# A change to a kernel

A Trainium2 kernel in raw Bass. Each change is traced through the code before it is run; then its result is given, and at the end why.

## The inputs

From the reference program:

~~~python
kernel_name = 'mk_hybrid_d1_jaxref_r8_a47c65'
~~~

The reference program's inputs, by name, type and shape:

~~~text
L0_attn_a_hidden_states: float32 [2, 512, 256]
L0_attn_a_w_qkv: float32 [768, 256]
L0_attn_a_b_qkv: float32 [768]
L0_attn_a_w_out: float32 [256, 256]
L0_attn_a_b_out: float32 [256]
L0_attn_b_q_kernel: float32 [16, 256, 128]
L0_attn_b_kv_kernel: float32 [2, 8, 256, 128]
L0_attn_b_out_kernel: float32 [16, 128, 256]
L0_attn_b_q_norm_scale: float32 [128]
L0_attn_b_k_norm_scale: float32 [128]
L0_ffn_wg_router: float32 [32, 256]
L0_ffn_w_gate: float32 [32, 256, 176]
L0_ffn_w_up: float32 [32, 256, 176]
L0_ffn_w_down: float32 [32, 176, 256]
L0_ffn_ws_gate: float32 [256, 352]
L0_ffn_ws_up: float32 [256, 352]
L0_ffn_ws_down: float32 [352, 256]
~~~

## The kernel

This version passes the check below. Parts that the changes do not touch are left out, as marked.

~~~python
from contextlib import ExitStack
import concourse.bass as bass
import numpy as np
from concourse import mybir
ALU = mybir.AluOpType
ACT = mybir.ActivationFunctionType
F32 = mybir.dt.float32
F32R = mybir.dt.float32r
BF16 = mybir.dt.bfloat16
I32 = mybir.dt.int32
U16 = mybir.dt.uint16
U32 = mybir.dt.uint32
X = mybir.AxisListType.X
P = 128
D = 256
DC = D // P
TOK = 1024
TILES = TOK // P
BATCHES = 2
BT = TILES // BATCHES
SEQ = BT * P
E = 32
TOP_K = 6
F_EXP = 176
F_SH = 352
CAP = 2 * (TOK * TOP_K // E)
SLOTS = E * CAP
ST = 2
MAIN = ST * P
assert CAP == MAIN + P
MOST_FULL = min(E, (TOK * TOP_K) // (MAIN + 1))
CLEARED = 16 * (SLOTS // P // (2 * TOP_K) + -(-E // (2 * TOP_K)))
ROUNDS = (MOST_FULL + 7) // 8
F_HALF = F_EXP // 2
GU = 2 * F_EXP
EW = DC * GU + 2 * D
SHT = (F_SH + P - 1) // P
SW = 3 * D
LOGITS, PICKS, PLACES, FULL = range(1, 5)
NOWHERE = 1.0e6
NQ = 16
NKV = 8
HD = 128
WINDOW = 128
QKV_B = (NQ + 2 * NKV) * HD
WB = QKV_B - 4 * HD
CH = 4
K_CHUNKS = NKV // CH
Q_CHUNKS = NQ // CH
CHUNKS = 2 * K_CHUNKS + Q_CHUNKS
T_ORDER = [2, 3, 0, 1, 4, 5]
PLACE = [0, 1, 2, 3, 2, 3]
T_STEP = [3, 4, 4, 5, 6, 7]
SCALE_B = 0.08838834764831845
EPS_LN = 1e-5
EPS_RMS = 1e-6
MASKED = -1e30
OVER = 21504
STEPS_RSQRT = 12
STEPS_A = 2 * BT + STEPS_RSQRT + 2 * BT
STEPS_B = 2 * BT + STEPS_RSQRT + BT * (2 * STEPS_RSQRT + 1) + 3 * NKV * BT
RSQRT_MAGIC = float(0x5F3759DF)
class Steps:
    def __init__(self, engine, sem, base=0):
        self.engine, self.sem, self.base, self.n = engine, sem, base, 0
    def did(self, instruction):
        self.n += 1
        return instruction.then_inc(self.sem, 1)
    def wait(self):
        self.engine.wait_ge(self.sem, self.base + self.n)
def program(nc, x_in, w_qkv_a, b_qkv_a, w_out_a, b_out_a, w_qkv_b, w_out_b, q_scale, k_scale, w_router,
            w_shared, w_gate_up, w_down, identity_in, before_in, rope_in, mask_in, slot_rows, expert_out, out):
    with ExitStack() as ctx:
        def sb(name, shape, dt=F32):
            return ctx.enter_context(nc.sbuf_tensor(name, shape, dt))
        def sem(name):
            return ctx.enter_context(nc.semaphore(name))
# ... lines 78 to 83 left out
        raw = sb("raw", [P, 2, EW])
# ... lines 85 to 87 left out
        before = sb("before", [P, 2, P], BF16)
# ... lines 89 to 105 left out
        def part(start, *shape):
            n = int(np.prod(shape))
            v = over[:, start:start + n]
            names = " ".join(f"d{k}" for k in range(len(shape)))
            if len(shape) > 1:
                v = v.rearrange(f"p ({names}) -> p {names}",
                                **{f"d{k}": s for k, s in enumerate(shape[:-1])})
            return v, start + n
# ... lines 114 to 160 left out
        bank = [ctx.enter_context(nc.psum_tensor(f"bank{k}", [P, 512], F32)) for k in range(8)]
# ... lines 162 to 171 left out
        def phase(prefix, names):
            return {n: sem(f"{prefix}_{n}") for n in names.split()}
# ... lines 174 to 182 left out
        def split(t, n):
            return t.rearrange("p (c n) -> p c n", c=n)
        def rsqrt_step(k, steps, value, eps, scale, n):
# ... lines 186 to 201 left out
            steps.did(op)
        def normalise(steps, first, ready, count=BT):
            tiles = [x_tok[:, bass.ds(first + i, 1), :].rearrange("p o d -> p (o d)") for i in range(count)]
            for i in range(count):
# ... lines 206 to 213 left out
            for i in range(count):
                nc.vector.tensor_scalar(xn[:, i, :], tiles[i], mean_var[:, i, 0:1], rstd[:, 0, i:i + 1],
                                        ALU.subtract, ALU.mult).then_inc(ready, 1)
        def transpose_batch(done):
            for c in range(DC):
                for i in range(BT):
                    last = nc.tensor.transpose(bank[c][:, i * P:(i + 1) * P], xn[:, i, c * P:(c + 1) * P],
                                               identity[:, :])
                last.then_inc(done, 1)
        def matmul3(out, hi, lo, rhs_hi, rhs_lo, start, stop):
            nc.tensor.matmul(out, hi, rhs_lo, start=start, stop=False)
            nc.tensor.matmul(out, lo, rhs_hi, start=False, stop=False)
            return nc.tensor.matmul(out, hi, rhs_hi, start=False, stop=stop)
        wa_hi = halves[:, 0, 0:DC * 3 * D].rearrange("p (c n) -> p c n", c=DC)
        wa_lo = halves[:, 1, 0:DC * 3 * D].rearrange("p (c n) -> p c n", c=DC)
        def wb(k, c, chunk):
            n = CH * HD
            if chunk == CHUNKS - 1:
                return (xT_hi, xT_lo)[k][:, c, SEQ:SEQ + n]
            return halves[:, k, c * WB + chunk * n:c * WB + (chunk + 1) * n]
        def places(n, start, *shape):
            size = int(np.prod(shape))
            return [halves[:, k, start:start + n * size].rearrange("p (k n) -> p k n", k=n) for k in range(2)], \
                start + n * size
        (wf_hi, wf_lo), at = places(2, 0, SW)
        (h_hi, h_lo), at = places(2, at, SEQ)
        (we_hi, we_lo), at = places(2, at, EW)
# ... lines 241 to 243 left out
        def shared_loads(sp, s):
            for j in range(SHT):
                if j >= 2:
                    sp.wait_ge(s["whi"], j - 1)
                    sp.wait_ge(s["wlo"], j - 1)
                sp.dma_start(raw[:, j % 2, 0:SW], w_shared[j]).then_inc((s["raw0"], s["raw1"])[j % 2], 16)
        def expert_traffic(sp, s):
            ins, outs = (s["in0"], s["in1"]), (s["out0"], s["out1"])
            rows_of, out_of = (t.rearrange("(e r) d -> e r d", r=CAP) for t in (slot_rows, expert_out))
            row_view, out_view = (t[:, 0:MAIN, :].rearrange("e (p m) d -> e p (m d)", m=ST)
                                  for t in (rows_of, out_of))
            def gate_up(e, par, early=False):
                if early:
                    sp.wait_ge(s["wlo"], e + 2)
                else:
                    sp.wait_ge(s["ewlo"], e - 1)
                sp.dma_start(raw[:, 1 - par, 0:DC * GU],
                             w_gate_up[bass.ds(e, 1)].rearrange("o p n -> p (o n)")) \
                    .then_inc((s["raw1"], s["raw0"])[par], 16)
            def down(e, par, early=False):
                if not early:
                    sp.wait_ge(s["edlo"], e - 1)
                sp.dma_start(raw[0:F_HALF, 1 - par, DC * GU:EW],
                             w_down[bass.ds(e, 1)].rearrange("o p n -> p (o n)")) \
                    .then_inc((s["dn0"], s["dn1"])[par], 16)
            def rows(e, par, early=False):
                if not early:
                    sp.wait_ge(s["t_mm"], e - 1)
                sp.dma_start(rows_in[:, par].rearrange("p m d -> p (m d)"),
                             row_view[bass.ds(e, 1)].rearrange("o p n -> p (o n)")).then_inc(ins[par], 16)
            def results(e, par):
                sp.wait_ge(s["copied"], ST * e + ST)
                sp.dma_start(out_view[bass.ds(e, 1)].rearrange("o p n -> p (o n)"),
                             rows_out[:, par].rearrange("p m d -> p (m d)")).then_inc(outs[par], 16)
            for e in range(2):
                gate_up(e, e, early=True)
                down(e, e, early=True)
            sp.wait_ge(s["sent"], 16 * TILES * TOP_K)
            for e in range(2):
                rows(e, e, early=True)
            for e in range(2):
                rows(e + 2, e)
                gate_up(e + 2, e)
                if e:
                    results(e - 1, 1 - e)
                down(e + 2, e)
            with sp.Fori(1, E // 2 - 1) as k:
                for par in range(2):
                    e = 2 * k + par
                    rows(e + 2, par)
                    gate_up(e + 2, par)
                    results(e - 1, 1 - par)
                    down(e + 2, par)
            results(E - 3, (E - 3) % 2)
            sp.wait_ge(s["routed"], FULL)
            count = sp.value_load(full_count[0:1, 0:1], min_val=1, max_val=MOST_FULL)
            def load_more(j, first=False):
                for done in (s["edlo"], s["t_mm"]):
                    sp.wait_ge(done, E - 1 if first else j + E)
                e = sp.value_load(full_ids[0:1, bass.ds(j, 1)], min_val=0, max_val=E - 1)
                sp.dma_start(raw[:, 1, 0:DC * GU],
                             w_gate_up[bass.ds(e, 1)].rearrange("o p n -> p (o n)")).then_inc(s["raw1"], 16)
                sp.dma_start(raw[0:F_HALF, 1, DC * GU:EW],
                             w_down[bass.ds(e, 1)].rearrange("o p n -> p (o n)")).then_inc(s["dn0"], 16)
                sp.dma_start(rows_in[:, 0, 0, :], rows_of[bass.ds(e, 1), MAIN:CAP, :]
                             .rearrange("o p d -> p (o d)")).then_inc(s["in0"], 16)
                return e
            load_more(0, first=True)
            for e in range(E - 2, E):
                results(e, e % 2)
            with sp.Fori(0, count) as j:
                e = sp.value_load(full_ids[0:1, bass.ds(j, 1)], min_val=0, max_val=E - 1)
                load_more(j + 1)
                sp.wait_ge(s["copied"], j + (ST * E + 1))
                sp.dma_start(out_of[bass.ds(e, 1), MAIN:CAP, :].rearrange("o p d -> p (o d)"),
                             rows_out[:, 0, 0, :]).then_inc(s["out0"], 16)
        @block.sync
        def _(sp):
            xv = x_in.rearrange("(b i p) d -> b p i d", b=BATCHES, p=P)
            for b in range(BATCHES):
                sp.dma_start(x_tok[:, b * BT:(b + 1) * BT, :], xv[b]).then_inc(x_loaded, 16)
            sp.dma_start(identity[:, :], identity_in).then_inc(const_loaded, 16)
            sp.dma_start(w_raw_a[:, :, :], w_qkv_a.rearrange("(c p) n -> p c n", p=P)).then_inc(wa_loaded, 16)
            sp.dma_start(b_qkv_sb[:, :], b_qkv_a).then_inc(wa_loaded, 16)
            sp.dma_start(w_out_a_sb[:, :, :], w_out_a.rearrange("(c p) n -> p c n", p=P)) \
# ... lines 329 to 389 left out
                def scores(q):
                    if q >= 2:
                        pe.wait_ge(a["exp"], BT * b + q - 1)
                    for c in range(DC):
                        last = nc.tensor.matmul(bank[q % 2][:, :], qkT[:, c, q * P:(q + 1) * P],
                                                qkT[:, DC + c, :], start=c == 0, stop=c == DC - 1)
                    last.then_inc(a["s_mm"], 1)
                def probs_transposed(q):
                    pe.wait_ge(a["p"], BT * b + q + 1)
                    if q >= 2:
                        pe.wait_ge(a["pt"], BT * b + q - 1)
                    for k in range(BT):
                        last = nc.tensor.transpose(bank[2 + q % 2][:, k * P:(k + 1) * P],
                                                   p_a[:, q % 2, k * P:(k + 1) * P], identity[:, :])
                    last.then_inc(a["pt_mm"], 1)
# ... lines 405 to 424 left out
        def ffn_pe(pe, s):
# ... lines 426 to 462 left out
            def down(j, h):
                u = 2 * j + h
                pe.wait_ge(s["hhi"], u + 1)
                pe.wait_ge(s["hlo"], u + 1)
                for m in range(DC):
                    w = slice(2 * D + m * P, 2 * D + (m + 1) * P)
                    last = matmul3(bank[2 * h + m][:, :], wf_hi[:, j % 2, w], wf_lo[:, j % 2, w],
                                   h_hi[:, h, :], h_lo[:, h, :], j == 0, j == SHT - 1)
                last.then_inc(s["d_mm"], 1)
# ... lines 472 to 485 left out
            for i in range(TILES):
# ... lines 487 to 493 left out
                if i % 2:
                    last.then_inc(s["yt_mm"], 1)
            def turn_rows(k, par, first=False):
                e = 2 * k + par
                pe.wait_ge((s["in0"], s["in1"])[par], 16 * k + 16)
                if first:
                    pe.wait_ge(s["x"], TILES // 2)
                else:
                    pe.wait_ge(s["tlo"], DC * e)
                for c in range(DC):
                    for m in range(ST):
                        last = nc.tensor.transpose(bank[c][:, m * P:(m + 1) * P],
                                                   rows_in[:, par, m, c * P:(c + 1) * P], identity[:, :])
                last.then_inc(s["t_mm"], 1)
            def gate_up(k, par, m, early):
                e = 2 * k + par
                u = ST * e + m
                v = ST * par + m
                if m == 0:
                    pe.wait_ge(s["whi"], e + SHT + 1)
                    pe.wait_ge(s["ewlo"], e + 1)
                    pe.wait_ge(s["tlo"], DC * e + DC)
                if not (early and v < 2):
# ... lines 517 to 522 left out
                last.then_inc(s["gu_mm"], 1)
            def turn_hidden(u, v, early=False):
                pe.wait_ge(s["h"], u + 1)
                if not (early and v < 2):
                    pe.wait_ge(s["htlo"], u - 1)
                for k in range(2):
                    last = nc.tensor.transpose(bank[4 + v % 2][0:F_HALF, k * P:(k + 1) * P],
                                               h_sb[:, v % 2, k * F_HALF:(k + 1) * F_HALF], identity[:, :])
                last.then_inc(s["ht_mm"], 1)
            def down_rows(e, par, m, u, v, early=False):
                if m == 0:
                    pe.wait_ge(s["dhi"], e + 1)
                    pe.wait_ge(s["edlo"], e + 1)
                pe.wait_ge(s["htlo"], u + 1)
                if not (early and v < 2):
                    pe.wait_ge(s["copied"], u - 1)
                for k in range(2):
                    h = slice(k * P, (k + 1) * P)
                    w = slice(DC * GU + k * D, DC * GU + (k + 1) * D)
                    last = matmul3(bank[6 + v % 2][:, 0:D], he_hi[0:F_HALF, v % 2, h], he_lo[0:F_HALF, v % 2, h],
                                   we_hi[0:F_HALF, par, w], we_lo[0:F_HALF, par, w], k == 0, k == 1)
                last.then_inc(s["dn_mm"], 1)
            def pair(k, early=False, end=False):
                for v in range(2 * ST):
                    par, m = v // ST, v % ST
                    u = 2 * ST * k + v
                    gate_up(k, par, m, early)
                    if m == 0 and not (end and par):
                        turn_rows(k + par, 1 - par)
                    if not (early and v < 1):
                        turn_hidden(u - 1, (v - 1) % (2 * ST), early)
                    if not (early and v < 2):
                        w = (v - 2) % (2 * ST)
                        down_rows((u - 2 - w % ST) // ST if early else 2 * k + (v - 2) // ST, w // ST, w % ST,
                                  u - 2, w, early)
# ... lines 558 to 567 left out
            with pe.Fori(0, count) as j:
                pe.wait_ge(s["in0"], 16 * j + 16 * (E // 2 + 1))
                pe.wait_ge(s["tlo"], DC * j + DC * E)
                for c in range(DC):
                    last = nc.tensor.transpose(bank[c][:, 0:P], rows_in[:, 0, 0, c * P:(c + 1) * P],
                                               identity[:, :])
                last.then_inc(s["t_mm"], 1)
                pe.wait_ge(s["whi"], j + (E + SHT + 1))
                pe.wait_ge(s["ewlo"], j + (E + 1))
                pe.wait_ge(s["tlo"], DC * j + DC * (E + 1))
                pe.wait_ge(s["h"], j + ST * E)
# ... lines 579 to 588 left out
                last.then_inc(s["ht_mm"], 1)
                pe.wait_ge(s["edlo"], j + (E + 1))
                pe.wait_ge(s["htlo"], j + (ST * E + 1))
                pe.wait_ge(s["copied"], j + ST * E)
                for k in range(2):
                    h, w = slice(k * P, (k + 1) * P), slice(DC * GU + k * D, DC * GU + (k + 1) * D)
                    last = matmul3(bank[6][:, 0:D], he_hi[0:F_HALF, 0, h], he_lo[0:F_HALF, 0, h],
                                   we_hi[0:F_HALF, 0, w], we_lo[0:F_HALF, 0, w], k == 0, k == 1)
                last.then_inc(s["dn_mm"], 1)
        def attention_b_pe(pe):
            pe.wait_ge(bb["whi"], 2 * DC)
            pe.wait_ge(bb["wlo"], 2 * DC)
            pe.wait_ge(wb_loaded, 32)
            with pe.Fori(0, BATCHES) as b:
# ... lines 603 to 606 left out
                def project(i, c):
                    n = CHUNKS * i + c
                    if n >= 2:
                        prev = CHUNKS * ((n - 2) // CHUNKS), (n - 2) % CHUNKS
                        if prev[1] < K_CHUNKS + Q_CHUNKS:
                            done = (K_CHUNKS + Q_CHUNKS) * (prev[0] // CHUNKS) + prev[1] + 1
                            pe.wait_ge(bb["sq"], (K_CHUNKS + Q_CHUNKS) * BT * b + done)
                            pe.wait_ge(bb["rotated"], (K_CHUNKS + Q_CHUNKS) * BT * b + done)
                        else:
                            pe.wait_ge(bb["v"], K_CHUNKS * BT * b + K_CHUNKS * (prev[0] // CHUNKS)
# ... lines 617 to 622 left out
                def transposed(i, m):
# ... lines 624 to 631 left out
                    for k in range(CH):
                        last = nc.tensor.transpose(bank[2][:, k * P:(k + 1) * P], roped[PLACE[c]][:, k, :],
                                                   identity[:, :])
                    last.then_inc(bb["t_mm"], 1)
                def scores(i, g):
                    n = NKV * i + g
# ... lines 638 to 648 left out
                def probs_transposed(i, g):
                    n = NKV * i + g
                    base = NKV * BT * b
                    pe.wait_ge(bb["p"], base + n + 1)
                    if n >= 1:
                        pe.wait_ge(bb["pt"], base + n)
                    for k in range(2) if i else (1,):
                        for h in range(2):
                            last = nc.tensor.transpose(bank[3][:, (2 * k + h) * P:(2 * k + h + 1) * P],
                                                       p_b[:, n % 2, h, k * P:(k + 1) * P], identity[:, :])
                    last.then_inc(bb["pt_mm"], 1)
# ... lines 660 to 672 left out
                def project_out(i, g):
                    pe.wait_ge(bb["e"], NKV * (BT * b + i) + g + 1)
                    if g == 0 and i:
                        pe.wait_ge(bb["x"], BT * b + i)
                    for h in range(2 * g, 2 * g + 2):
                        last = nc.tensor.matmul(bank[4][:, 0:D], encT[:, h, :], w_out_b_sb[:, h, :],
                                                start=h == 0, stop=h == NQ - 1)
                    last.then_inc(bb["o_mm"], 1)
# ... lines 681 to 706 left out
        def _(pe):
            attention_a_pe(pe)
            ffn_pe(pe, f[0])
            attention_b_pe(pe)
            ffn_pe(pe, f[1])
# ... lines 712 to 722 left out
                def exponentials(q):
                    act.wait_ge(a["max"], BT * b + q + 1)
                    if q >= 2:
                        act.wait_ge(a["pt_mm"], BT * b + q - 1)
                    nc.scalar.activation(p_a[:, q % 2, :], bank[q % 2][:, :], ACT.Exp, bias=nb[:, q, 0:1],
                                         scale=1.0 / 16.0, accum_out=lsum[:, q, 0:1]).then_inc(a["exp"], 1)
                def copy_probs(q):
                    act.wait_ge(a["pt_mm"], BT * b + q + 1)
                    nc.scalar.activation(pT_a[:, :, q * P:(q + 1) * P], split(bank[2 + q % 2][:, :], BT),
                                         ACT.Copy).then_inc(a["pt"], 1)
# ... lines 733 to 741 left out
        def ffn_act(act, s):
# ... lines 743 to 747 left out
            def shared_weights(j):
                act.wait_ge((s["raw0"], s["raw1"])[j % 2], 16 * (j // 2) + 16)
                if j >= 2:
                    act.wait_ge(s["d_mm"], 2 * (j - 1))
                nc.scalar.activation(wf_hi[:, j % 2, :], raw[:, j % 2, 0:SW], ACT.Copy).then_inc(s["whi"], 1)
# ... lines 753 to 772 left out
            def split_gate_up(k, par, early=False):
                act.wait_ge((s["raw1"], s["raw0"])[par], 16 * k + (32, 48)[par])
                if not early:
                    act.wait_ge(s["gu_mm"], ST * (2 * k + par) - ST)
                nc.scalar.activation(we_hi[:, par, 0:DC * GU], raw[:, 1 - par, 0:DC * GU], ACT.Copy) \
                    .then_inc(s["whi"], 1)
            def split_down(k, par, early=False):
                act.wait_ge((s["dn0"], s["dn1"])[par], 16 * k + 16)
                if not early:
                    act.wait_ge(s["dn_mm"], ST * (2 * k + par) - ST)
                nc.scalar.activation(we_hi[0:F_HALF, par, DC * GU:EW], raw[0:F_HALF, 1 - par, DC * GU:EW],
                                     ACT.Copy).then_inc(s["dhi"], 1)
            def split_rows(k, par, early=False):
                e = 2 * k + par
                act.wait_ge(s["t_mm"], e + 1)
                if not early:
                    act.wait_ge(s["gu_mm"], ST * e - ST)
                for c in range(DC):
                    nc.scalar.activation(xe_hi[:, par, c * MAIN:(c + 1) * MAIN], bank[c][:, 0:MAIN], ACT.Copy) \
                        .then_inc(s["thi"], 1)
            def silu(u, v, early=False):
                act.wait_ge(s["gu_mm"], u + 1)
                if not (early and v < 2):
                    act.wait_ge(s["h"], u - 1)
                nc.scalar.activation(gate_sb[:, v % 2, :], bank[2 + v % 2][:, 0:F_EXP], ACT.Silu) \
                    .then_inc(s["gate"], 1)
            def split_hidden(u, v, early=False):
                act.wait_ge(s["ht_mm"], u + 1)
                if not (early and v < 2):
                    act.wait_ge(s["dn_mm"], u - 1)
                nc.scalar.activation(he_hi[0:F_HALF, v % 2, :], bank[4 + v % 2][0:F_HALF, 0:2 * P], ACT.Copy) \
                    .then_inc(s["hthi"], 1)
            def copy_result(k, u, v, early=False):
                act.wait_ge(s["dn_mm"], u + 1)
                if v % ST == 0 and not early:
                    act.wait_ge((s["out0"], s["out1"])[v // ST], 16 * k)
                nc.scalar.activation(rows_out[:, v // ST, v % ST, :], bank[6 + v % 2][:, 0:D], ACT.Copy) \
                    .then_inc(s["copied"], 1)
            def pair(k, early=False, end=False, behind=0):
                for v in range(2 * ST):
                    par, m = v // ST, v % ST
                    u = 2 * ST * k + v
                    if m == 0 and not (end and par):
                        split_gate_up(k + par, 1 - par, early and par == 0)
                    silu(u, v, early)
                    if m == 0 and not (end and par):
                        split_rows(k + par, 1 - par, early and par == 0)
                    if not (early and v < 1):
                        split_hidden(u - 1, (v - 1) % (2 * ST), early)
                    if not (early and v < 2):
                        copy_result(k if v >= 2 else k - 1, u - 2, (v - 2) % (2 * ST), early or (behind and v < 2))
                    if m == 1 and not (end and par):
                        split_down(k + par, 1 - par, early and par == 0)
# ... lines 826 to 838 left out
            with act.Fori(0, count) as j:
                act.wait_ge(s["raw1"], 16 * j + 16 * (E // 2 + 2))
                nc.scalar.activation(we_hi[:, 0, 0:DC * GU], raw[:, 1, 0:DC * GU], ACT.Copy) \
                    .then_inc(s["whi"], 1)
                act.wait_ge(s["t_mm"], j + (E + 1))
                for c in range(DC):
                    nc.scalar.activation(xe_hi[:, 0, c * MAIN:c * MAIN + P], bank[c][:, 0:P], ACT.Copy) \
                        .then_inc(s["thi"], 1)
                act.wait_ge(s["dn0"], 16 * j + 16 * (E // 2 + 1))
                nc.scalar.activation(we_hi[0:F_HALF, 0, DC * GU:EW], raw[0:F_HALF, 1, DC * GU:EW], ACT.Copy) \
                    .then_inc(s["dhi"], 1)
                act.wait_ge(s["gu_mm"], j + (ST * E + 1))
                nc.scalar.activation(gate_sb[:, 0, :], bank[2][:, 0:F_EXP], ACT.Silu).then_inc(s["gate"], 1)
                act.wait_ge(s["ht_mm"], j + (ST * E + 1))
                nc.scalar.activation(he_hi[0:F_HALF, 0, :], bank[4][0:F_HALF, 0:2 * P], ACT.Copy) \
                    .then_inc(s["hthi"], 1)
                act.wait_ge(s["dn_mm"], j + (ST * E + 1))
                act.wait_ge(s["out0"], 16 * j + 16 * (E // 2))
                nc.scalar.activation(rows_out[:, 0, 0, :], bank[6][:, 0:D], ACT.Copy).then_inc(s["copied"], 1)
        def attention_b_act(act):
# ... lines 859 to 864 left out
            with act.Fori(0, BATCHES) as b:
# ... lines 866 to 868 left out
                def square(i, c):
                    act.wait_ge(bb["proj"], CHUNKS * (BT * b + i) + c + 1)
                    src = bank[c % 2][:, :]
                    if c < K_CHUNKS + Q_CHUNKS:
                        n = (K_CHUNKS + Q_CHUNKS) * i + c
                        if n >= 2:
                            act.wait_ge(bb["sum"], (K_CHUNKS + Q_CHUNKS) * BT * b + n - 1)
                        nc.scalar.activation(squares[:, c % 2, :], src, ACT.Square).then_inc(bb["sq"], 1)
                    else:
                        k = (c - K_CHUNKS - Q_CHUNKS) * CH * HD
                        nc.scalar.activation(v_b[:, i % 3, k:k + CH * HD], src, ACT.Copy).then_inc(bb["v"], 1)
                def copy_transposed(i, m):
                    c = T_ORDER[m]
                    act.wait_ge(bb["t_mm"], (K_CHUNKS + Q_CHUNKS) * (BT * b + i) + m + 1)
                    if c < K_CHUNKS:
                        dst = kT[:, i % 3, c * CH:(c + 1) * CH, :]
                    else:
                        dst = qT[:, i % 2, (c - K_CHUNKS) * CH:(c - K_CHUNKS + 1) * CH, :]
                    nc.scalar.activation(dst, split(bank[2][:, :], CH), ACT.Copy).then_inc(bb["t"], 1)
                def exponentials(i, g):
                    n = NKV * i + g
                    keys = slice(0 if i else P, 2 * P)
                    act.wait_ge(bb["max"], NKV * BT * b + n + 1)
                    if n >= 2:
                        act.wait_ge(bb["pt_mm"], NKV * BT * b + n - 1)
                    for h in range(2):
                        last = nc.scalar.activation(p_b[:, n % 2, h, keys], s_b[:, n % 2, h, keys], ACT.Exp,
                                                    bias=nb[:, n % 4, h:h + 1],
                                                    scale=rqs[:, i % 2, 2 * g + h:2 * g + h + 1],
                                                    accum_out=lsum[:, n % 4, h:h + 1])
                    last.then_inc(bb["exp"], 1)
                def copy_probs(i, g):
                    n = NKV * i + g
                    act.wait_ge(bb["pt_mm"], NKV * BT * b + n + 1)
                    if n >= 2:
                        act.wait_ge(bb["e_mm"], NKV * BT * b + n - 1)
                    k = slice(0 if i else 1, 2)
                    nc.scalar.activation(pT_b[:, n % 2, k, :], split(bank[3][:, :], 2)[:, k, :],
                                         ACT.Copy).then_inc(bb["pt"], 1)
                def copy_encoded(i, g):
                    act.wait_ge(bb["e_mm"], NKV * (BT * b + i) + g + 1)
                    if i:
                        act.wait_ge(bb["o_mm"], NKV * (BT * b + i - 1) + g + 1)
                    nc.scalar.activation(encT[:, 2 * g:2 * g + 2, :], split(bank[7][:, 0:D], 2),
                                         ACT.Copy).then_inc(bb["e"], 1)
# ... lines 914 to 935 left out
        def _(act):
            attention_a_act(act)
            ffn_act(act, f[0])
            attention_b_act(act)
            ffn_act(act, f[1])
        def spread(t, n):
            return t.unsqueeze(2).to_broadcast([P, t.shape[1], n])
        def attention_a_dve(dve):
            dve.wait_ge(a["whi"], 1)
            nc.vector.tensor_tensor(wa_lo, w_raw_a, wa_hi.bitcast(F32), ALU.subtract).then_inc(a["wlo"], 1)
            dve.wait_ge(x_loaded, 16 * BATCHES)
            with dve.Fori(0, BATCHES) as b:
                steps = Steps(dve, a["step"], b * STEPS_A)
                normalise(steps, BT * b, a["xn"])
                for c in range(DC):
                    dve.wait_ge(a["xhi"], DC * b + c + 1)
                    nc.vector.tensor_tensor(xT_lo[:, c, 0:SEQ], bank[c][:, :], xT_hi[:, c, 0:SEQ].bitcast(F32),
                                            ALU.subtract).then_inc(a["xlo"], 1)
                for k in range(2):
                    dve.wait_ge(a["v_mm"], 2 * b + k + 1)
                    nc.vector.tensor_copy(v_a[:, 2 * k:2 * k + 2, :], split(bank[6 + k][:, :], 2)) \
                        .then_inc(a["v"], 1)
                def maximum(q):
                    dve.wait_ge(a["s_mm"], BT * b + q + 1)
                    steps.did(nc.vector.reduce_max(mx[:, q, 0:1], bank[q % 2][:, :], axis=X))
                    steps.wait()
                    nc.vector.tensor_scalar(nb[:, q, 0:1], mx[:, q, 0:1], -1.0 / 16.0, None, ALU.mult) \
                        .then_inc(a["max"], 1)
                def probabilities(q):
                    dve.wait_ge(a["exp"], BT * b + q + 1)
                    steps.did(nc.vector.reciprocal(rl[:, q, 0:1], lsum[:, q, 0:1]))
                    steps.wait()
                    nc.vector.tensor_scalar(p_a[:, q % 2, :], p_a[:, q % 2, :], rl[:, q, 0:1], None, ALU.mult) \
                        .then_inc(a["p"], 1)
# ... lines 970 to 980 left out
        def add_experts(dve, s, steps, i, picks):
            dve.wait_ge((s["got0"], s["got1"])[i % 2], 16 * TOP_K * (i // 2 + 1))
            for k in range(TOP_K):
                op = nc.vector.scalar_tensor_tensor(x_tok[:, i, :], picks[:, k, :], slot_gate[:, i, k:k + 1],
                                                    x_tok[:, i, :], ALU.mult, ALU.add)
                if k < TOP_K - 1:
                    steps.did(op)
                    steps.wait()
            op.then_inc(s["x2"], 1)
        def ffn_dve(dve, s, x_ready, x_count, tiles, between=None):
# ... lines 991 to 993 left out
            for hb in range(BATCHES):
                for c in range(DC):
                    dve.wait_ge(s["xhi"], DC * hb + c + 1)
                    tok = slice(hb * SEQ, (hb + 1) * SEQ)
                    nc.vector.tensor_tensor(xT_lo[:, c, tok], bank[2 * hb + c][:, :],
                                            xT_hi[:, c, tok].bitcast(F32), ALU.subtract).then_inc(s["xlo"], 1)
            dve.wait_ge(s["route_mm"], 1)
            logits = split(bank[6][:, 0:TILES * E], TILES)
# ... lines 1002 to 1005 left out
            def shared_weights(j):
                dve.wait_ge(s["whi"], j + 1)
                nc.vector.tensor_tensor(wf_lo[:, j % 2, :], raw[:, j % 2, 0:SW],
                                        wf_hi[:, j % 2, :].bitcast(F32), ALU.subtract).then_inc(s["wlo"], 1)
            shared_weights(0)
            dve.wait_ge(s["exp"], 1)
# ... lines 1012 to 1097 left out
            for u in range(2 * SHT):
# ... lines 1099 to 1108 left out
                nc.vector.tensor_tensor(h_lo[:, h, :], hid[:, h, :], h_hi[:, h, :].bitcast(F32),
                                        ALU.subtract).then_inc(s["hlo"], 1)
                if h == 0 and 1 <= j < SHT - 1:
                    shared_weights(j + 1)
# ... lines 1113 to 1115 left out
                    .then_inc(s["y1"], 1)
            for k in range(TILES // 2):
                dve.wait_ge(s["yt_mm"], k + 1)
                xt = x_tok[:, 2 * k:2 * k + 2, :]
                nc.vector.tensor_tensor(xt, xt, split(bank[4 + k][:, :], 2), ALU.add).then_inc(s["x"], 1)
            def split_rows(k, par, early=False):
                e = 2 * k + par
                if not early:
                    dve.wait_ge(s["gu_mm"], ST * e - ST)
                for c in range(DC):
                    x = slice(c * MAIN, (c + 1) * MAIN)
                    dve.wait_ge(s["thi"], DC * e + c + 1)
                    nc.vector.tensor_tensor(xe_lo[:, par, x], bank[c][:, 0:MAIN], xe_hi[:, par, x].bitcast(F32),
                                            ALU.subtract).then_inc(s["tlo"], 1)
            def hidden(u, v, early=False):
                dve.wait_ge(s["gate"], u + 1)
                if not (early and v < 2):
                    dve.wait_ge(s["ht_mm"], u - 1)
                nc.vector.tensor_tensor(h_sb[:, v % 2, :], gate_sb[:, v % 2, :], bank[2 + v % 2][:, F_EXP:GU],
                                        ALU.mult).then_inc(s["h"], 1)
            def split_hidden(u, v, early=False):
                dve.wait_ge(s["hthi"], u + 1)
                if not (early and v < 2):
                    dve.wait_ge(s["dn_mm"], u - 1)
                nc.vector.tensor_tensor(he_lo[0:F_HALF, v % 2, :], bank[4 + v % 2][0:F_HALF, 0:2 * P],
                                        he_hi[0:F_HALF, v % 2, :].bitcast(F32), ALU.subtract) \
                    .then_inc(s["htlo"], 1)
            def pair(k, early=False, end=False):
                for v in range(2 * ST):
                    par, m = v // ST, v % ST
                    u = 2 * ST * k + v
                    hidden(u, v, early)
                    if m == 0 and not (end and par):
                        split_rows(k + par, 1 - par, early and par == 0)
                    if not (early and v < 1):
                        split_hidden(u - 1, (v - 1) % (2 * ST), early)
            split_rows(0, 0, early=True)
            pair(0, early=True)
            with dve.Fori(1, E // 2 - 1) as k:
                pair(k)
            pair(E // 2 - 1, end=True)
            split_hidden(ST * E - 1, 2 * ST - 1)
            count = dve.value_load(full_count[0:1, 0:1], min_val=1, max_val=MOST_FULL)
            with dve.Fori(0, count) as j:
                for c in range(DC):
                    x = slice(c * MAIN, c * MAIN + P)
                    dve.wait_ge(s["thi"], DC * j + (DC * E + c + 1))
                    nc.vector.tensor_tensor(xe_lo[:, 0, x], bank[c][:, 0:P], xe_hi[:, 0, x].bitcast(F32),
                                            ALU.subtract).then_inc(s["tlo"], 1)
                dve.wait_ge(s["gate"], j + (ST * E + 1))
                nc.vector.tensor_tensor(h_sb[:, 0, :], gate_sb[:, 0, :], bank[2][:, F_EXP:GU], ALU.mult) \
                    .then_inc(s["h"], 1)
                dve.wait_ge(s["hthi"], j + (ST * E + 1))
                nc.vector.tensor_tensor(he_lo[0:F_HALF, 0, :], bank[4][0:F_HALF, 0:2 * P],
                                        he_hi[0:F_HALF, 0, :].bitcast(F32), ALU.subtract) \
                    .then_inc(s["htlo"], 1)
            steps.wait()
            for i in range(tiles):
                add_experts(dve, s, steps, i, picks[:, i % 2])
                if between and i < DC:
                    between(i)
        def split_weights_b(c):
            w_raw = split(w_raw_b, DC)
            nc.vector.wait_ge(bb["whi"], 2 * c + 2)
            part_hi = halves[:, 0, c * WB:(c + 1) * WB]
            nc.vector.tensor_tensor(halves[:, 1, c * WB:(c + 1) * WB], w_raw[:, c, 0:WB],
                                    part_hi.bitcast(F32), ALU.subtract).then_inc(bb["wlo"], 1)
            nc.vector.tensor_tensor(wb(1, c, CHUNKS - 1), w_raw[:, c, WB:QKV_B],
                                    wb(0, c, CHUNKS - 1).bitcast(F32), ALU.subtract).then_inc(bb["wlo"], 1)
        def attention_b_dve(dve):
            dve.wait_ge(bb["tab"], 4)
            KQ = K_CHUNKS + Q_CHUNKS
            with dve.Fori(0, BATCHES) as b:
                steps = Steps(dve, bb["step"], b * STEPS_B)
                dve.wait_ge(f[0]["x2"], BT * b + BT)
                normalise(steps, BT * b, bb["xn"])
                for c in range(DC):
                    dve.wait_ge(bb["xhi"], DC * b + c + 1)
                    nc.vector.tensor_tensor(xT_lo[:, c, 0:SEQ], bank[c][:, :], xT_hi[:, c, 0:SEQ].bitcast(F32),
                                            ALU.subtract).then_inc(bb["xlo"], 1)
                def residual(i):
                    dve.wait_ge(bb["o_mm"], NKV * (BT * b + i + 1))
                    xt = x_tok[:, bass.ds(BT * b + i, 1), :].rearrange("p o d -> p (o d)")
                    nc.vector.tensor_tensor(xt, xt, bank[4][:, 0:D], ALU.add).then_inc(bb["x"], 1)
# ... lines 1200 to 1217 left out
                def sums(i, c):
                    dve.wait_ge(bb["sq"], KQ * (BT * b + i) + c + 1)
                    nc.vector.reduce_sum(ss[:, i % 2, c * CH:(c + 1) * CH], split(squares[:, c % 2, :], CH),
                                         axis=X).then_inc(bb["sum"], 1)
# ... lines 1222 to 1237 left out
                def probabilities(i, g, newton):
                    n = NKV * i + g
                    keys = slice(0 if i else P, 2 * P)
                    dve.wait_ge(bb["exp"], NKV * BT * b + n + 1)
                    steps.did(nc.vector.reciprocal(rl[:, n % 4, :], lsum[:, n % 4, :]))
                    newton()
                    steps.wait()
                    for h in range(2):
                        last = nc.vector.tensor_scalar(p_b[:, n % 2, h, keys], p_b[:, n % 2, h, keys],
                                                       rl[:, n % 4, h:h + 1], None, ALU.mult)
                    last.then_inc(bb["p"], 1)
                    newton()
                class Norms:
                    def __init__(self, i):
                        self.i, self.k, self.keys, self.on = i, 0, True, False
                    def start(self, c):
                        if c in (K_CHUNKS - 1, KQ - 1):
                            self.on, self.k, self.keys = True, 0, c == K_CHUNKS - 1
# ... lines 1256 to 1274 left out
                    def finish(self):
                        while self.on:
                            self.step()
# ... lines 1278 to 1307 left out
        def _(dve):
            attention_a_dve(dve)
            ffn_dve(dve, f[0], a["x"], 2 * BATCHES, BT, split_weights_b)
            attention_b_dve(dve)
            ffn_dve(dve, f[1], bb["x"], TILES, TILES)
        def fetch(s, i, picks):
            for k in range(TOP_K):
                nc.gpsimd.indirect_dma_start(
                    out=picks[:, k, :], out_offset=None, in_=expert_out,
                    in_offset=bass.IndirectOffsetOnAxis(ap=slot_ids[:, i, k:k + 1], axis=0),
                    bounds_check=SLOTS - 1, oob_is_err=False).then_inc((s["got0"], s["got1"])[i % 2], 16)
        def add_late_experts(i, steps):
            nc.gpsimd.wait_ge((f[0]["got0"], f[0]["got1"])[i % 2], 16 * TOP_K * (i // 2 + 1))
            weights = slot_gate[:, i, :].unsqueeze(2).to_broadcast([P, TOP_K, D])
            steps.did(nc.gpsimd.tensor_tensor(late_picks, late_picks, weights, ALU.mult))
            for n, of in ((3, 3), (1, 1), (1, 2)):
                steps.wait()
                steps.did(nc.gpsimd.tensor_tensor(late_picks[:, 0:n, :], late_picks[:, 0:n, :],
                                                  late_picks[:, of:of + n, :], ALU.add))
            steps.wait()
            nc.gpsimd.tensor_tensor(x_tok[:, i, :], x_tok[:, i, :], late_picks[:, 0, :], ALU.add) \
                .then_inc(f[0]["x2"], 1)
        def make_tables(pool):
            pool.wait_ge(rope_loaded, 16 * 7)
            pool.wait_ge(f[0]["hlo"], 2 * SHT)
            for k in range(4):
                nc.gpsimd.tensor_tensor(tables[:, k], rope_raw[:, k % 2],
                                        scales_raw[:, k, :].unsqueeze(1).to_broadcast([P, BT, HD]), ALU.mult) \
                    .then_inc(bb["tab"], 1)
        def ffn_pool(pool, s, tiles, between=None):
            pool.wait_ge(s["routed"], PLACES)
            for i in range(TILES):
                for k in range(TOP_K):
                    nc.gpsimd.indirect_dma_start(
                        out=slot_rows, out_offset=bass.IndirectOffsetOnAxis(ap=slot_ids[:, i, k:k + 1], axis=0),
                        in_=xn[:, i, :], in_offset=None, bounds_check=SLOTS - 1, oob_is_err=False) \
                        .then_inc(s["sent"], 16)
            def split_gate_up(k, par, early=False):
                e = 2 * k + par
                pool.wait_ge(s["whi"], e + SHT + 1)
                if not early:
                    pool.wait_ge(s["gu_mm"], ST * e - ST)
                w = slice(0, DC * GU)
                nc.gpsimd.tensor_tensor(we_lo[:, par, w], raw[:, 1 - par, w], we_hi[:, par, w].bitcast(F32),
                                        ALU.subtract).then_inc(s["ewlo"], 1)
            def split_down(k, par, early=False):
                e = 2 * k + par
                pool.wait_ge(s["dhi"], e + 1)
                if not early:
                    pool.wait_ge(s["dn_mm"], ST * e - ST)
                w = slice(DC * GU, EW)
                nc.gpsimd.tensor_tensor(we_lo[0:F_HALF, par, w], raw[0:F_HALF, 1 - par, w],
                                        we_hi[0:F_HALF, par, w].bitcast(F32), ALU.subtract) \
                    .then_inc(s["edlo"], 1)
            for par in range(2):
                split_gate_up(0, par, early=True)
                split_down(0, par, early=True)
            if between:
                between(pool)
            with pool.Fori(1, E // 2) as k:
                for par in range(2):
                    split_gate_up(k, par)
                    split_down(k, par)
            pool.wait_ge(s["routed"], FULL)
            count = pool.value_load(full_count[0:1, 0:1], min_val=1, max_val=MOST_FULL)
            with pool.Fori(0, count) as j:
                pool.wait_ge(s["whi"], j + (E + SHT + 1))
                pool.wait_ge(s["gu_mm"], j + ST * E)
                w = slice(0, DC * GU)
                nc.gpsimd.tensor_tensor(we_lo[:, 0, w], raw[:, 1, w], we_hi[:, 0, w].bitcast(F32),
                                        ALU.subtract).then_inc(s["ewlo"], 1)
                pool.wait_ge(s["dhi"], j + (E + 1))
                pool.wait_ge(s["dn_mm"], j + ST * E)
                w = slice(DC * GU, EW)
                nc.gpsimd.tensor_tensor(we_lo[0:F_HALF, 0, w], raw[0:F_HALF, 1, w],
                                        we_hi[0:F_HALF, 0, w].bitcast(F32), ALU.subtract).then_inc(s["edlo"], 1)
            pool.wait_ge(s["raw1"], 16 * count + 16 * (E // 2 + 2))
            pool.wait_ge(s["dn0"], 16 * count + 16 * (E // 2 + 1))
            pool.wait_ge(s["in0"], 16 * count + 16 * (E // 2 + 1))
            pool.wait_ge(s["out1"], 16 * (E // 2))
            pool.wait_ge(s["out0"], 16 * count + 16 * (E // 2))
            for i in range(tiles):
                if i >= 2:
                    pool.wait_ge(s["x2"], i - 1)
                fetch(s, i, picks[:, i % 2])
        @block.gpsimd
        def _(pool):
            nc.gpsimd.iota(expert_ids[:, :], pattern=[[1, E]], base=0, channel_multiplier=0,
                           allow_small_or_imprecise_dtypes=True).then_inc(made, 1)
            nc.gpsimd.memset(zeros, 0.0).then_inc(made, 1)
            pool.wait_ge(wo_a_loaded, 32)
            with pool.Fori(0, BATCHES) as b:
                pool.wait_ge(a["xn"], BT * b + BT)
                xt = x_tok[:, bass.ds(BT * b, BT), :]
                nc.gpsimd.tensor_tensor(xt, xt, b_out_sb.unsqueeze(1).to_broadcast([P, BT, D]), ALU.add) \
                    .then_inc(a["bias"], 1)
            pool.wait_ge(cleared, CLEARED)
            ffn_pool(pool, f[0], BT, make_tables)
            KQ = K_CHUNKS + Q_CHUNKS
            steps = Steps(pool, added)
            for b in range(BATCHES):
                for i in range(BT):
                    if b == 0:
                        pool.wait_ge(f[0]["x2"], BT + i if i else BT - 1)
                        fetch(f[0], BT + i, late_picks)
                    for c in range(KQ):
                        n = KQ * (BT * b + i) + c
                        pool.wait_ge(bb["rotated"], n + 1)
                        if c >= 4:
                            pool.wait_ge(bb["t_mm"], KQ * (BT * b + i) + T_ORDER.index(c - 2) + 1)
                        elif i:
                            last = c if c < K_CHUNKS else c + 2
                            pool.wait_ge(bb["t_mm"], KQ * (BT * b + i - 1) + T_ORDER.index(last) + 1)
                        nc.gpsimd.tensor_tensor(roped[PLACE[c]], rope_a[:, c % 2], rope_b[:, c % 2],
                                                ALU.add).then_inc(bb["rot"], 1)
# ... lines 1423 to 1433 left out
def constants():
    one = np.uint16(0x3F80)
    identity = np.eye(P, dtype=np.float32)
    before = np.stack([np.triu(np.full((P, P), one), 1), np.full((P, P), one)], 1)
    frac = np.arange(0, HD, 2, dtype=np.float32) / HD
    angle = np.arange(SEQ, dtype=np.float32)[:, None] / np.float32(10000.0) ** frac
    cos, sin = np.cos(angle), np.sin(angle)
    rope = np.stack([np.concatenate([cos, cos], 1), np.concatenate([-sin, sin], 1)])
    rope = np.ascontiguousarray(rope.reshape(2, BT, P, HD).transpose(2, 0, 1, 3)).astype(np.float32)
    q, s = np.arange(P)[:, None], np.arange(P)[None, :]
    mask = np.stack([np.where(s > q, 0, MASKED), np.where(s <= q, 0, MASKED)], 1).astype(np.float32)
    return identity, before, rope, mask
def kernel(L0_attn_a_hidden_states, L0_attn_a_w_qkv, L0_attn_a_b_qkv, L0_attn_a_w_out, L0_attn_a_b_out,
# ... lines 1447 to 1451 left out
    def arr(t):
        return np.asarray(t)
# ... lines 1454 to 1458 left out
    def hidden_tiles(w):
        w = np.pad(arr(w), ((0, 0), (0, pad)))
        return w.reshape(DC, P, SHT, P).transpose(2, 1, 0, 3).reshape(SHT, P, D)
# ... lines 1462 to 1466 left out
    identity, before, rope, mask = constants()
# ... lines 1468 to 1488 left out
    args = [nc.dram_tensor(n, v.shape, mybir.dt.from_np(v.dtype), kind="ExternalInput").ap()
            for n, v in arrays.items()]
    out = nc.dram_tensor("out_x", (TOK, D), F32, kind="ExternalOutput").ap()
    slot_rows, expert_out = (nc.dram_tensor(n, (SLOTS, D), F32, kind="Internal").ap()
# ... lines 1493 to 1497 left out
~~~

## The check

Each version is built for the chip and then run in the instruction-level simulator with its race detector on. The run must end, and the outputs must be finite and agree with the reference within bounds. A version can fail by a data race, a semaphore race, a deadlock, NaN or inf, wrong values, a read of memory that it has not written, or a refusal by the build. The simulator fills memory that was never written with NaN and refuses most reads of bytes that still belong to an earlier tile.

## Change 1, to the kernel above

~~~diff
--- before.py
+++ after.py
@@ -1140,6 +1140,15 @@
                 nc.vector.tensor_tensor(he_lo[0:F_HALF, v % 2, :], bank[4 + v % 2][0:F_HALF, 0:2 * P],
                                         he_hi[0:F_HALF, v % 2, :].bitcast(F32), ALU.subtract) \
                     .then_inc(s["htlo"], 1)
+            def split_down(k, par, early=False):
+                e = 2 * k + par
+                dve.wait_ge(s["dhi"], e + 1)
+                if not early:
+                    dve.wait_ge(s["dn_mm"], ST * e - ST)
+                w = slice(DC * GU, EW)
+                nc.vector.tensor_tensor(we_lo[0:F_HALF, par, w], raw[0:F_HALF, 1 - par, w],
+                                        we_hi[0:F_HALF, par, w].bitcast(F32), ALU.subtract) \
+                    .then_inc(s["edlo"], 1)
             def pair(k, early=False, end=False):
                 for v in range(2 * ST):
                     par, m = v // ST, v % ST
@@ -1149,7 +1158,10 @@
                         split_rows(k + par, 1 - par, early and par == 0)
                     if not (early and v < 1):
                         split_hidden(u - 1, (v - 1) % (2 * ST), early)
+                    if m == 1 and not (end and par):
+                        split_down(k + par, 1 - par, early and par == 0)
             split_rows(0, 0, early=True)
+            split_down(0, 0, early=True)
             pair(0, early=True)
             with dve.Fori(1, E // 2 - 1) as k:
                 pair(k)
@@ -1162,6 +1174,10 @@
                     dve.wait_ge(s["thi"], DC * j + (DC * E + c + 1))
                     nc.vector.tensor_tensor(xe_lo[:, 0, x], bank[c][:, 0:P], xe_hi[:, 0, x].bitcast(F32),
                                             ALU.subtract).then_inc(s["tlo"], 1)
+                w = slice(DC * GU, EW)
+                dve.wait_ge(s["dhi"], j + (E + 1))
+                nc.vector.tensor_tensor(we_lo[0:F_HALF, 0, w], raw[0:F_HALF, 1, w],
+                                        we_hi[0:F_HALF, 0, w].bitcast(F32), ALU.subtract).then_inc(s["edlo"], 1)
                 dve.wait_ge(s["gate"], j + (ST * E + 1))
                 nc.vector.tensor_tensor(h_sb[:, 0, :], gate_sb[:, 0, :], bank[2][:, F_EXP:GU], ALU.mult) \
                     .then_inc(s["h"], 1)
@@ -1350,24 +1366,13 @@
                 w = slice(0, DC * GU)
                 nc.gpsimd.tensor_tensor(we_lo[:, par, w], raw[:, 1 - par, w], we_hi[:, par, w].bitcast(F32),
                                         ALU.subtract).then_inc(s["ewlo"], 1)
-            def split_down(k, par, early=False):
-                e = 2 * k + par
-                pool.wait_ge(s["dhi"], e + 1)
-                if not early:
-                    pool.wait_ge(s["dn_mm"], ST * e - ST)
-                w = slice(DC * GU, EW)
-                nc.gpsimd.tensor_tensor(we_lo[0:F_HALF, par, w], raw[0:F_HALF, 1 - par, w],
-                                        we_hi[0:F_HALF, par, w].bitcast(F32), ALU.subtract) \
-                    .then_inc(s["edlo"], 1)
             for par in range(2):
                 split_gate_up(0, par, early=True)
-                split_down(0, par, early=True)
             if between:
                 between(pool)
             with pool.Fori(1, E // 2) as k:
                 for par in range(2):
                     split_gate_up(k, par)
-                    split_down(k, par)
             pool.wait_ge(s["routed"], FULL)
             count = pool.value_load(full_count[0:1, 0:1], min_val=1, max_val=MOST_FULL)
             with pool.Fori(0, count) as j:
@@ -1376,11 +1381,6 @@
                 w = slice(0, DC * GU)
                 nc.gpsimd.tensor_tensor(we_lo[:, 0, w], raw[:, 1, w], we_hi[:, 0, w].bitcast(F32),
                                         ALU.subtract).then_inc(s["ewlo"], 1)
-                pool.wait_ge(s["dhi"], j + (E + 1))
-                pool.wait_ge(s["dn_mm"], j + ST * E)
-                w = slice(DC * GU, EW)
-                nc.gpsimd.tensor_tensor(we_lo[0:F_HALF, 0, w], raw[0:F_HALF, 1, w],
-                                        we_hi[0:F_HALF, 0, w].bitcast(F32), ALU.subtract).then_inc(s["edlo"], 1)
             pool.wait_ge(s["raw1"], 16 * count + 16 * (E // 2 + 2))
             pool.wait_ge(s["dn0"], 16 * count + 16 * (E // 2 + 1))
             pool.wait_ge(s["in0"], 16 * count + 16 * (E // 2 + 1))
~~~

### Trace

1. The hunks in order.
 - DVE hunk 1: adds `split_down`, which reads `raw[0:88, 1-par, 704:1216]` and `we_hi` and writes `we_lo`. It waits `dhi` and `dn_mm` and increments `edlo`.
 - DVE hunk 2: calls it at `m == 1` in `pair`, and once before `pair(0)`.
 - DVE hunk 3: in the late loop, a subtract on columns 704:1216 of `raw[0:88, 1]` after `dhi >= j+33`. It increments `edlo` and has no `dn_mm` wait.
 - Pool hunk 1: removes `split_down` and its calls. `split_gate_up`, with `ewlo`, stays.
 - Pool hunk 2: removes the late down split with its `dhi` and `dn_mm` waits.

2. Constants: E=32, ST=2, DC=2, GU=352, DC*GU=704, EW=1216, F_HALF=88. The new operands are fp32 or bitcast fp32 views in SBUF, and both inputs start at partition 0. The two-quadrant hang that the Trainium skill describes for VectorE therefore does not arise. No new name is read: `wf_hi`-style buffers are untouched, and `we_hi` columns 704:1216 are written by ACT before `dhi`.

3. Is the new DVE call in `pair` ordered against PE readers of `we_lo`? For e=2, `split_down(1, 0)` runs in `pair(0)` at v=3 and waits `dn_mm >= 2*2-2 = 2`, which is both units of expert 0, the last user of par 0. For e=31, at k=15, v=1, it waits `dn_mm >= 60`, which is units 0..59, through expert 29. That covers the overwrite.

4. Can those waits form a cycle? At k=15, v=1, DVE needs `dn_mm >= 60`, so PE must have done unit 59. PE does it in its own v=1 through `down_rows(..., u-2)` with u=61, which needs `htlo >= 60`. DVE gave that at v=0 through `split_hidden(u - 1)` with u-1=59. The ACT side has the matching `split_down` at m==1 with the same wait, and it increments `dhi` before DVE needs it. For e=0, the ACT opening lines 826-838 are left out; the printed `dhi` count is e+1. SP's `down(e+2)` waits `edlo >= e+1`, given one expert earlier. No cycle appears in the printed lines.

5. The late DVE subtract dropped `dn_mm >= j + 64`. Does a PE read of `we_lo[.., 0, 704:1216]` from late trip j-1 remain ordered before it? ACT trip j-1 has `act.wait_ge(s["dn_mm"], j + (ST * E + 1))`, which with j-1 is j+64, before its trip j increments `dhi`. DVE waits that `dhi`, so for j >= 1 the order passes through ACT. For j=0, ACT's last `copy_result` lies in left-out lines. PE's units of expert 30 (60, 61) are the ones to cover. SP's `load_more(0)` precedes `results(30)`, so that path does not close it. PE's own order helps: ACT's trip 0 waits `t_mm >= 33`, issued after PE's main work, but issue is not needed here, since the Trainium skill's PSUM page says matmuls start and complete in program order. The late transpose completes after unit 61's matmuls, and ACT's `dhi` follows that `t_mm` wait. Covered.

6. Who waits on `edlo`? PE's `down_rows` and late loop, SP's `down`, and SP's `load_more`. Previously Pool issued `ewlo` for expert e and then `edlo` for e on one queue, so `edlo` also stood for the gate/up split. Now `edlo` comes from DVE alone. In the main part SP's `gate_up` waits `ewlo` itself (`s["ewlo"], e - 1`), so it does not lean on `edlo`. `load_more` is different: `for done in (s["edlo"], s["t_mm"])` guards a DMA into `raw[:, 1, 0:DC*GU]`, the gate/up bytes, with no `ewlo`.

7. First call, `load_more(0, first=True)`: waits `edlo >= 31`, `t_mm >= 31`. The bytes were last read by Pool for expert 30 (par 0 uses `raw[:, 1]`), giving `ewlo` 31. Is that read over? Just before, SP ran `results(29)`, waiting `copied >= 2*29+2 = 60`, hence unit 59 through PE. PE issues unit 59 at u=61, after `gate_up` for expert 30 at u=60, where `pe.wait_ge(s["ewlo"], e + 1)` demands 31. The first call is thus ordered by a side path, not by `edlo`.

8. Inside the loop, j=0: SP runs `load_more(1)`, waiting `edlo >= 33` and `t_mm >= 33`, then DMAs into `raw[:, 1, 0:704]`. The last reader is Pool's late trip 0: `nc.gpsimd.tensor_tensor(we_lo[:, 0, w], raw[:, 1, w], ...)`, giving `ewlo` 33. What does `edlo` 33 now prove? DVE trip 0 has waited `thi` 65 and 66 and `dhi` 33. ACT gives these after copying `raw` gate/up to `we_hi`, the rows and the down part; none of these waits on `ewlo` 33. `t_mm` 33 comes from PE's transposes, which stand above `pe.wait_ge(s["ewlo"], j + (E + 1))`. So PE has not yet needed Pool either.

9. Does an earlier SP wait supply it? Between the calls SP runs `results(30)` and `results(31)`, waiting `copied >= 64`; that reaches `ewlo` 32 at most through PE's expert 31. The wait that would imply 33, `sp.wait_ge(s["copied"], j + (ST * E + 1))` = 65, stands after `load_more(j + 1)`. Hence Pool's read and SP's DMA write of the same 704 columns are unordered. Before the change, `edlo` 33 followed Pool's `ewlo` 33 instruction on the same engine, after its own waits.

10. Middle and last trips: j=2 waits `edlo >= 35`, with Pool's trip 2 `ewlo` 35 unproved. At j=count-1 the extra load still overwrites `raw[:, 1]`. Since `min_val=1` on `count`, the pair occurs at least once in each FFN. Both accesses can be pending together: after `whi` 34+SHT-1, Pool's two-input pass runs beside ACT's and DVE's smaller chain.

11. Remaining places. Pool's tail waits `out0 >= 16*count + 256`, which follows the last `copied`, hence the last DVE down split, so the later `fetch` into `picks` is not newly exposed. PE's late `down` still waits `edlo >= j+33`. `edlo` has one incrementing engine, so no mixed increments arise.

12. Weighing: the counts match and no cycle or illegal operand was found. The fault met first is the refill of `raw[:, 1, 0:704]` by `load_more(j + 1)` against Pool's late gate/up subtract, which only the old same-queue `edlo` covered. Wrong values could follow if the DMA lands early, but the unordered pair is there on every schedule. The forecast is a data race.

Verdict before the run: it fails with a data race (chance of passing: 6 in 100).

### Result

The version failed with a data race.

~~~text
RaceCondition: Single-core race (core 0)
WRITE(raw) without proper synchronization with prior op READ(raw) which is Pool instruction #94, but this WRITE is only synchronized with Pool instructions through #93. The current op is SDMA packets on HWDGE queue of SP (qSPDynamicHW) engines 0,1,2,3,4,5,6,7,8,9,10,11,12,13,14,15 (#164 on engine 0).
Prior Instruction I-7457 :  PL TensorTensor wait:S[f0_gu_mm]>=R[Pool_tmp_7454] out=[dt.float32r@halves_set+9728:[[14336, 128], [1, 704]]] in=[dt.float32@raw_set+1216:[[2432, 128], [1, 704]], dt.float32@halves_set+2560:[[14336, 128], [1, 704]]] op=AluOpType.subtract  update:S[f0_ewlo]++1
Current Instruction I-270 :  SP DMACopy out=[dt.float32@raw_set+1216:[[2432, 128], [1, 704]], R64[SP_bcreg0_lo:SP_bcreg0_hi]] in=[dt.float32@in_w_gate_up_set:R[SP_tmp_268][[704, 128], [1, 704]], R64[SP_bcreg0_lo:SP_bcreg0_hi]] queue=qSPDynamicHW mode=Copy oob_is_err=True cce_op=AluOpType.bypass single_packet=False ant_dge_precooked=True  update:S[f0_raw1]+=16
  F
~~~

## Trying a fix

Steps 6, 8 and 9 found it: SP's gate/up DMA, I-270, overwrites `raw` at column 1216 while Pool's #94, I-7457, is unproved; SP knows Pool through #93. `load_more` must wait for `ewlo` at its existing counts, before all its loads.

~~~diff
--- before.py
+++ after.py
@@ -299,5 +299,5 @@
             count = sp.value_load(full_count[0:1, 0:1], min_val=1, max_val=MOST_FULL)
             def load_more(j, first=False):
-                for done in (s["edlo"], s["t_mm"]):
+                for done in (s["ewlo"], s["edlo"], s["t_mm"]):
                     sp.wait_ge(done, E - 1 if first else j + E)
                 e = sp.value_load(full_ids[0:1, bass.ds(j, 1)], min_val=0, max_val=E - 1)
~~~

The first call now needs `ewlo` 31, and `load_more(j + 1)` needs `ewlo` j+33, exactly what Pool's late trip j posts. That subtract depends on `load_more(j)` and earlier PE work, not on this refill, so no cycle should form. The remaining risk is a left-out reuse of `raw` or `halves` between phases that leaned on Pool's former down split, or a later fault in the second FFN. The printed waits look complete, so passing is likely. Chance of passing: 88 in 100.

The patched version passed the check.

The run confirms that the wait for `ewlo` cures the race in both FFNs as simulated; the patched version was not run on a chip. It undoes no line of the change. In `load_more(j + 1)` it also holds the down and row loads behind Pool's gate/up subtract, as the old `edlo` did. The gate/up DMA is the first of the three loads, so issuing the down and row loads before it, with the wait for `ewlo` just above the gate/up DMA, would let them go ahead of that wait. For the first call it repeats an order that step 7 found.

## Why change 1 failed

The rule is the message's: a write must be synchronized with the prior read. Before the change, Pool's queue order made `edlo` cover both subtracts. A chip can be harmed too (not run): the Trainium skill's architecture overview says engines are independent and synchronize only through semaphores, so new weights can replace `raw` under the subtract and corrupt `we_lo`.

The trace in hindsight. Steps 6, 8 and 9 decided it, and they hold. The message does not name the trip. The late loop is likely, because step 7's first-call ordering holds: `copied` 60 needs unit 59, issued after the wait for `ewlo` 31.

Step 2 is false where it says "The new operands are fp32 or bitcast fp32 views": the output `we_lo` lies in `halves`, which the message prints as float32r. It changes nothing in the finding.

The patched version keeps DVE's late subtract without a `dn_mm` wait, so the checker accepts the order that step 5 derived. Step 4 rested partly on left-out ACT lines.

To carry over. When a subtract moves from one engine's queue to another together with its semaphore increment, check each wait on that semaphore for other reads it covered only because they came earlier on the old queue; here `edlo` also guarded the gate/up columns of `raw`.
